# A change to a kernel

A Trainium2 kernel in raw Bass. Each change is traced through the code before it is run; then its result is given, and at the end why.

## The inputs

The reference program's inputs, by name, type and shape:

~~~text
L0_attn_x: float32 [8, 512, 256]
L0_attn_ln_w: float32 [2, 256]
L0_attn_ln_b: float32 [2, 256]
L0_attn_in_proj_w: float32 [2, 1160, 256]
L0_attn_conv_w: float32 [2, 640, 4]
L0_attn_conv_b: float32 [2, 640]
L0_attn_dt_bias: float32 [2, 8]
L0_attn_A_log: float32 [2, 8]
L0_attn_D: float32 [2, 8]
L0_attn_rms_w: float32 [2, 512]
L0_attn_out_proj_w: float32 [2, 256, 512]
L0_ffn_gate_w: float32 [256, 8]
L0_ffn_gate_b: float32 [8]
L0_ffn_w1: float32 [8, 256, 2048]
L0_ffn_b1: float32 [8, 2048]
L0_ffn_w2: float32 [8, 1024, 256]
L0_ffn_b2: float32 [8, 256]
~~~

## The kernel

This version passes the check below. Parts that the changes do not touch are left out, as marked.

~~~python
from contextlib import ExitStack
import concourse.bass as bass
from concourse import mybir
F32 = mybir.dt.float32
F16 = mybir.dt.float16
I32 = mybir.dt.int32
U32 = mybir.dt.uint32
ALU = mybir.AluOpType
ACT = mybir.ActivationFunctionType
AX = mybir.AxisListType
P = 128
NB, T, D = 8, 512, 256
NK = T // P
# ... lines 14 to 22 left out
NE, FF = 8, 1024
# ... lines 24 to 36 left out
NJ = (2 * NTOK) // P + NE - 1
NRUN = NJ
NJ += -NJ % WB
NJT = NJ + WB
# ... lines 41 to 57 left out
MAMBA_UNITS = 2 * NB
# ... lines 59 to 65 left out
        self.eng, self.sem, self.base, self.per, self.n = eng, sem, per * unit, per, 0
# ... lines 67 to 80 left out
        self.first, self.last, self.s3, self.before = first, last, s3, before
# ... lines 82 to 86 left out
class Chunk:
    def __init__(self, st, k):
        ahead = 1 if k == NK else 0
        self.k, self.u = k % NK, st.u + ahead
        self.q = (st.q + ahead) % 2
        self.kq, self.n = k % 2, NK * self.u + self.k
        self.layer = st.next_layer if ahead else st.layer
        self.u6, self.st = (NCOUNT_Z * self.u), st
    def use(self, kind):
        off = USES[f"{kind}{self.k}"]
        if isinstance(self.u, int):
            if self.u == 0 and off < 0:
                off = 0
            if self.u == MAMBA_UNITS - 1 and off == 8:
                off = 7
        return 8 * self.u + off
# ... lines 103 to 118 left out
def build(nc, x, w_in, conv_w, conv_b, ln_w, ln_b, dt_bias, a_log, d_skip, rms_w, w_out,
# ... lines 120 to 127 left out
    with ctx:
        def sb(name, shape, dt=F32):
            return ctx.enter_context(nc.sbuf_tensor(name, shape, dt))
        def sem(name):
            return ctx.enter_context(nc.semaphore(name))
# ... lines 133 to 136 left out
        ones = sb("ones", [P, P])
# ... lines 138 to 148 left out
        lead, lead_top, lead_row = sb("lead", [P, 1]), sb("lead_top", [P, 1]), sb("lead_row", [P, 1])
# ... lines 150 to 182 left out
        hln = carve(2, NK, D)
# ... lines 184 to 187 left out
        wout = carve(2, 2, NCT, D, dt=F16)
        cw, cb = carve(2, NC, TAPS), carve(2, NC)
        lnw, lnb = carve(MAMBA_UNITS + 1, KD), carve(MAMBA_UNITS + 1, KD)
# ... lines 191 to 193 left out
        hres = carve(2, NK, D)
# ... lines 195 to 202 left out
        wout_raw = [carve(NCT, D, peek=True)]
# ... lines 204 to 207 left out
        wout_raw.append(carve(NCT, D, peek=True))
# ... lines 209 to 223 left out
        ob = carve(2, NK, D)
# ... lines 225 to 233 left out
        nt, end, nt_p, turned_nt = carve(NE), carve(NE), carve(NE), carve(NE)
# ... lines 235 to 238 left out
        cmp_ = carve(NJT, NE)
        e_tab, w_eq, w_row, b_row = carve(NJT), carve(WB), carve(WB), carve(WB, D)
# ... lines 241 to 243 left out
        yt = carve(WB, D)
        xq = carve(WB, QW)
        b2a = carve(NE, D)
        cmp_nt = carve(NJT, NE)
        ej, stj, usedj, tmpj = carve(NJT), carve(NJT), carve(NJT), carve(NJT)
        pos_j, is_first, is_lead = carve(NJT), carve(NJT), carve(NJT)
        plan_f = carve(3 * NJT + 2 * NE + WB)
        plan_i = carve(3 * NJT + 2 * NE + WB, dt=I32)
        fst, fmv = carve(NB, LG, 6), carve(NB, LG, 2)
        fve, fsd, frs, fnb = carve(NB, LG), carve(NB, LG), carve(NB, LG), carve(NB, LG)
        total = carve(NTILE, D)
# ... lines 255 to 259 left out
        high = carve(NTILE, D)
        pa = [ctx.enter_context(nc.psum_tensor(f"pa{i}", [P, T], F32)) for i in range(2)]
        pe_ = [ctx.enter_context(nc.psum_tensor(f"pe{i}", [P, T], F32)) for i in range(2)]
        pt = ctx.enter_context(nc.psum_tensor("pt", [P, T], F32))
        pm = ctx.enter_context(nc.psum_tensor("pm", [P, T], F32))
        py = ctx.enter_context(nc.psum_tensor("py", [P, T], F32))
# ... lines 266 to 276 left out
        LATE_TEMPS = routing_temps(py, D)
        LATE_LG, LATE_RK = py[:, 0:NK * NE], pz[:, 0:2 * NK * NE]
        CS, STEP, BTR = pm[:, 0:3 * NK * NH], pm[0:NK * NH, P:2 * P], pm[:, 0:NK * DS]
        OUT = pm[:, T - D:T]
# ... lines 281 to 297 left out
        pt_full, pt_free = sem("pt_full"), sem("pt_free")
# ... lines 299 to 315 left out
        g_ready = sem("g_ready")
        ss_ready = sem("ss_ready")
# ... lines 318 to 330 left out
        oh_ready = sem("oh_ready")
        slot_ready = sem("slot_ready")
        scattered = [sem("scattered0"), sem("scattered1")]
# ... lines 334 to 340 stand in the diff
        bias_in = sem("bias_in")
        xh_ready, x_done = sem("xh_ready"), sem("x_done")
        high0 = sem("high0")
# ... lines 344 to 348 left out
        gh_ready = sem("gh_ready")
# ... lines 350 to 375 left out
        def over_p(ap, k=None):
            return ap.unsqueeze(2).to_broadcast([ap.shape[0], NH, HD])
        block = ctx.enter_context(nc.Block())
        @block.sync
        def _(sp):
# ... lines 381 to 400 left out
            for dst, src in ((lnw, ln_w), (lnb, ln_b)):
                param(dst[:, 0:NB], src[:, 0:1].to_broadcast([P, NB, KD]))
                param(dst[:, NB:2 * NB + 1], src[:, 1:2].to_broadcast([P, NB + 1, KD]))
            param(dtb, dt_bias.unsqueeze(0).to_broadcast([P, 2, NH]))
            param(aneg, a_log.unsqueeze(0).to_broadcast([P, 2, NH]))
            param(dsk, d_skip.unsqueeze(0).to_broadcast([P, 2, NH]))
# ... lines 407 to 410 left out
            param(gb, gate_b.unsqueeze(0).to_broadcast([P, NE]))
# ... lines 412 to 425 left out
            def spread_steps(v, k):
                if v > 0:
                    sp.wait_ge(scan_done, 2 * (NK * (v - 1) + k + 1))
                sp.dma_start(step_b[:, k], step_rows[v % 2, k * NH:(k + 1) * NH].rearrange("h t -> (h t)").unsqueeze(0)
                             .to_broadcast([P, NH * P])).then_inc(step_in[k], 16)
# ... lines 431 to 435 left out
            for u in range(MAMBA_UNITS + 1):
                q = u % 2
                if u < MAMBA_UNITS:
# ... lines 439 to 445 left out
                if u + 1 < MAMBA_UNITS:
# ... lines 447 to 450 left out
                    sp.dma_start(rows(hx, u - 1), hres[:, 1 - q]).then_inc(hx_out[1 - q], 16)
                if 2 <= u < 2 + CLEAR_STEPS:
                    a, b = NTILE + (u - 2) * CLEAR, NTILE + (u - 1) * CLEAR
# ... lines 454 to 468 stand in the diff
                    sp.dma_start(x1_rows[b * T:(b + 1) * T, :].rearrange("(k p) d -> p k d", p=P),
                                 x1b[:, 1 - q, :, 0:D]).then_inc(stored[1 - q], 16)
                if u + 3 <= MAMBA_UNITS:
                    load_hln(u + 3)
                if u + 1 < MAMBA_UNITS:
# ... lines 474 to 479 left out
            def load_rows(i, r):
                row = sp.value_load(plan_i[0:1, bass.ds(WB * i + r, 1)], min_val=0, max_val=DUMMY + (WB - 1) * P)
# ... lines 482 to 491 left out
            sp.wait_ge(cleared, 16 * CLEAR_STEPS)
            for r in range(WB):
# ... lines 494 to 500 stand in the diff
                sp.wait_ge(stored[s], 16 * NB + 16)
            with sp.Fori(1, NGRP) as i:
# ... lines 503 to 512 left out
        def _(pe):
            def fill(st, name, product):
                bank, before = st.fill(name)
                at_least(pe, a_free[bank], before)
# ... lines 517 to 569 left out
            def logits(st, half):
                turned, before = st.fill(f"t{half}")
                pe.wait_ge(a_free[turned], before + 1)
                if st.epilogue:
                    pe.wait_ge(y_free, NK * MAMBA_UNITS)
                    dst, full = LATE_LG, lg_full
                else:
                    bank, before = st.fill("lg")
                    at_least(pe, a_free[bank], before)
# ... lines 579 to 585 left out
            def ranks(st):
                pe.wait_ge(oh_ready, st.u - NB)
                def go(bank):
                    for w, at in ((tri_lt, 0), (ones, NK * NE)):
# ... lines 590 to 597 left out
            def s3_fill(st, name):
                if name in ("t0", "t1"):
                    h_turned(st, int(name[1]))
                elif name == "lg":
# ... lines 602 to 605 left out
            def gate_sums():
                pe.wait_ge(params, 16 * N_PARAMS)
                for d in range(KD):
                    ins = pe.matmul(py[:, 0:NE], ones[:, :], gw[:, d, :], start=(d == 0), stop=(d == KD - 1))
                ins.then_inc(gate_sum, 1)
            def do_fills(st, names):
                for n in names:
                    if n in ONLY3:
                        s3_fill(st, n)
                    else:
                        s1_fill(st, n)
            def chunk_a(c):
# ... lines 618 to 621 left out
                at_least(pe, pt_free, c.use("a"))
# ... lines 623 to 634 left out
            def steps(v, vq):
                pe.wait_ge(a_ready, v + 1)
                at_least(pe, out_free, NK * (v - 1))
                for s, w in enumerate((tri_le, tri_gt, ones)):
# ... lines 639 to 671 left out
            def chunk_c(c):
                pe.wait_ge(g_ready, c.n + 1)
                pe.wait_ge(pt_free, c.use("o"))
# ... lines 675 to 678 left out
            def chunk_d(c):
                pe.wait_ge(pt_free, c.use("o") + 1)
                at_least(pe, out_free, c.n)
                if c.st.first and c.k == 0:
                    pe.wait_ge(prepared, 2)
                if not c.st.last:
                    if c.k == 0:
                        pe.wait_ge(ex_ready, c.u + 2)
                    elif c.k == 1:
                        pe.wait_ge(bs_ready, c.u + 2)
                elif c.k == 0:
                    pe.wait_ge(bs_ready, c.u + 1)
                passes = [(t, ab) for t in range(NCT) for ab in PASSES]
                for n, (t, (a, b)) in enumerate(passes):
                    ins = pe.matmul(OUT, gT[:, c.kq, a, t, :], wout[:, c.layer, b, t, :],
                                    start=(n == 0), stop=(n == len(passes) - 1))
                ins.then_inc(out_full, 1)
            def prologue(st):
# ... lines 697 to 706 left out
                chunk_cb(Chunk(st, NK))
                do_fills(st, ["c3"])
# ... lines 709 to 713 left out
                chunk_a(Chunk(st, NK))
                do_fills(st, ["z3"])
            def first(st):
                c = [Chunk(st, k) for k in range(NK + 1)]
# ... lines 718 to 732 left out
                chunk_d(c[0])
# ... lines 734 to 737 left out
                do_fills(st, ["c3"])
# ... lines 739 to 743 left out
                chunk_d(c[1])
# ... lines 745 to 752 left out
                chunk_d(c[2])
# ... lines 754 to 756 left out
                chunk_d(c[3])
            def plain(st):
                c = [Chunk(st, k) for k in range(NK + 1)]
# ... lines 760 to 775 left out
                chunk_d(c[0])
                chunk_cb(c[2])
                do_fills(st, ["c3"])
# ... lines 779 to 783 left out
                chunk_d(c[1])
# ... lines 785 to 794 left out
                chunk_d(c[2])
# ... lines 796 to 798 left out
                chunk_d(c[3])
            def routed(st):
                c = [Chunk(st, k) for k in range(NK + 1)]
# ... lines 802 to 814 left out
                chunk_d(c[0])
# ... lines 816 to 821 left out
                do_fills(st, ["c3"])
                chunk_s(c[2])
                chunk_a(c[3])
                chunk_d(c[1])
# ... lines 826 to 830 left out
                do_fills(st, ["lg"])
# ... lines 832 to 839 left out
                chunk_d(c[2])
# ... lines 841 to 844 left out
                chunk_d(c[3])
            def final(st):
                c = [Chunk(st, k) for k in range(NK)]
# ... lines 848 to 856 left out
                chunk_y(c[1])
                chunk_d(c[0])
                chunk_a(c[2])
# ... lines 860 to 871 stand in the diff
                chunk_d(c[1])
                chunk_c(c[3])
                chunk_d(c[2])
# ... lines 875 to 882 stand in the diff
                pe.wait_ge(slot_ready, NB - 1)
                pe.wait_ge(m_done, NK * MAMBA_UNITS)
                pe.wait_ge(x_done, 1)
                gate_bank(0, 0, 0, 0)
                turn(0, 1)
# ... lines 888 to 895 left out
            def experts(i):
                v = pe.value_load(plan_i[0:1, bass.ds(i + 2 * NJT, 1)], min_val=0, max_val=2047)
                return [v % 8, (v // 8) % 8, (v // 64) % 8], (v // 512) % 2, v // 1024
            def turn(i, r):
                b = r % WB
                pe.wait_ge(xq_in[b], 16 * (i + (r // WB + 1)))
                at_least(pe, x_done, WB * i + r)
                pe.sem_inc(hop, 1)
                for d in range(KD):
                    ins = pe.transpose(pt[:, d * P:(d + 1) * P], xq[:, b, d * P:(d + 1) * P], ident[:, :])
                ins.then_inc(f_t_full, 1)
            def hidden(i, r, ex_, halves=(0, 1)):
                turn(i, r + 1)
# ... lines 909 to 934 left out
            def result(i, r, p):
                b = r % WB
                pe.wait_ge(o_ready, WB * i + (r + 1))
                for half in range(2):
                    pe.wait_ge(act_done, 2 * (WB * i + r) + half + 1)
                    passes = [(hl, a, f) for f in range(4 * half, 4 * half + 4) for hl, a in ((0, acth), (0, actl), (1, acth))]
                    for n, (hl, a, f) in enumerate(passes):
                        ins = pe.matmul(py[:, 0:D], a[:, b, f, :], part(p, hl, W1N + f * D, D),
# ... lines 943 to 955 left out
            turn(0, 2)
# ... lines 957 to 959 left out
            turn(1, 0)
            products(0, 2, 0, (0, 1))
            result(0, 1, 0)
            turn(1, 1)
            products(1, 0, 0, (0, 1))
            result(0, 2, 0)
            turn(1, 2)
            products(1, 1, 0, (0, 1))
            result(1, 0, 0)
            turn(2, 0)
            products(1, 2, 0, (0,))
            pe.wait_ge(plan_done, 1)
# ... lines 972 to 980 left out
        def _(act_e):
            e = act_e
            def wait_fill(st, name):
                bank, before = st.fill(name)
                e.wait_ge(a_full[bank], before + 1)
                return bank, before
# ... lines 987 to 1003 left out
            def conv_silu(st, c):
                idx, ct, vq = CONV_ORDER.index(c), int(c[1]), 1 - st.q
                mq = (1 - st.q + idx) % 2
                bank, before = st.fill(c)
                e.wait_ge(a_free[bank], before + 1)
# ... lines 1009 to 1033 left out
            def chunk_a(c):
                n, kq = c.n, c.kq
                e.wait_ge(pt_full, c.use("a") + 1)
                at_least(e, xd_ready, n - 1)
                e.activation(xs[:, kq].rearrange("p h d -> p (h d)"), pt[:, :], ACT.Copy).then_inc(pt_free, 1)
            def chunk_c(c):
                kq = c.kq
                e.wait_ge(pt_full, c.use("o") + 1)
                e.activation(gT[:, kq, 0].rearrange("p c t -> p (c t)"), pt[:, :], ACT.Copy, scale=SG).then_inc(gh_ready, 1)
            def squares(c):
                q, n, kq = c.q, c.n, c.kq
                e.wait_ge(g_ready, n + 1)
                at_least(e, ss_ready, n)
                e.activation(junk, g[:, kq].rearrange("p h d -> p (h d)"), ACT.Square, scale=DI ** -0.5,
                             accum_out=ss[:, q, c.k:c.k + 1]).then_inc(ss_ready, 1)
            def chunk_d(c):
                if c.k == 0:
                    e.wait_ge(stored[c.q], 16 * c.st.h + 16)
                e.wait_ge(out_full, c.n + 1)
                e.activation(ob[:, c.q, c.k, :], OUT, ACT.Copy, scale=1.0 / S2).then_inc(out_free, 1)
# ... lines 1054 to 1065 left out
            def root_out(q, first, end_):
                e.wait_ge(ss_ready, NK * (MAMBA_UNITS - 1) + end_)
# ... lines 1068 to 1077 left out
            def x1_apply(st):
                wq = 1 - st.q
                e.wait_ge(r_rs, st.u - NB)
                before = st.h - 1 if wq == 1 else st.h
                e.wait_ge(stored[wq], 16 * before + 16)
                e.wait_ge(scattered[wq], 128 * (before - 4) + 16)
# ... lines 1084 to 1100 left out
            def prologue(st):
# ... lines 1102 to 1113 left out
                conv_first(st, "c3")
# ... lines 1115 to 1118 left out
                conv_silu(st, "c3")
                z_silu(st, 2)
                chunk_a(Chunk(st, NK))
# ... lines 1122 to 1125 left out
            def first(st):
                c = [Chunk(st, k) for k in range(NK + 1)]
# ... lines 1128 to 1139 left out
                chunk_d(c[0])
# ... lines 1141 to 1143 left out
                conv_first(st, "c3")
# ... lines 1145 to 1152 left out
                conv_silu(st, "c3")
# ... lines 1154 to 1157 left out
                chunk_d(c[1])
                ln_out(st, "ln0")
                chunk_c(c[3])
                chunk_d(c[2])
                ln_out(st, "ln1")
                chunk_d(c[3])
                squares(c[3])
                z_silu(st, 3)
            def plain(st):
                c = [Chunk(st, k) for k in range(NK + 1)]
# ... lines 1168 to 1181 left out
                chunk_d(c[0])
                conv_silu(st, "c2")
                conv_first(st, "c3")
# ... lines 1185 to 1189 left out
                chunk_d(c[1])
# ... lines 1191 to 1193 left out
                conv_silu(st, "c3")
# ... lines 1195 to 1199 left out
                chunk_d(c[2])
                chunk_c(c[3])
                squares(c[3])
                chunk_d(c[3])
                z_silu(st, 3)
            def routed(st):
                c = [Chunk(st, k) for k in range(NK + 1)]
# ... lines 1207 to 1216 left out
                chunk_d(c[0])
# ... lines 1218 to 1224 left out
                conv_first(st, "c3")
# ... lines 1226 to 1231 left out
                chunk_d(c[1])
# ... lines 1233 to 1237 left out
                conv_silu(st, "c3")
# ... lines 1239 to 1244 left out
                chunk_d(c[2])
                squares(c[3])
                z_silu(st, 3)
                chunk_d(c[3])
            def final(st):
                c = [Chunk(st, k) for k in range(NK)]
# ... lines 1251 to 1257 left out
                chunk_d(c[0])
# ... lines 1259 to 1268 left out
                chunk_d(c[1])
# ... lines 1270 to 1273 left out
                root_out(c[3].q, 3, NK)
                chunk_d(c[2])
                high_parts(2)
# ... lines 1277 to 1285 stand in the diff
                e.activation(b1v, b1a[:, :, 0:NF], ACT.Copy, scale=S1).then_inc(bias_ready, 1)
                x1_apply(st)
                gap_tanh(st)
            def rows_out(i, r):
                e.wait_ge(f_t_full, WB * i + (r + 1))
                e.activation(xh[:, r % WB].rearrange("p d t -> p (d t)"), pt[:, 0:KD * P], ACT.Copy).then_inc(xh_ready, 1)
# ... lines 1292 to 1322 left out
            def tile(i, r, ex_):
                rows_out(i, r + 1)
# ... lines 1325 to 1330 left out
                e.activation(b_row[:, r], b2a[:, bass.ds(ex_, 1), :].rearrange("p o d -> p (o d)"), ACT.Copy,
                             scale=w_row[:, r:r + 1]).then_inc(b_ready, 1)
            def planned(i, r):
                tile(i, r, e.value_load(plan_i[0:1, bass.ds(WB * i + (r + NJT), 1)], min_val=0, max_val=NE - 1))
            first = e.value_load(at_pos[0:1, 0:1], min_val=0, max_val=NE - 1)
            gate(0, 0, 0, first)
            e.activation(b2a, b2a, ACT.Copy, scale=S1 * S2).then_inc(bias_ready, 1)
            e.wait_ge(bias_ready, 2)
            rows_out(0, 1)
# ... lines 1340 to 1343 left out
            e.activation(b_row[:, 0], b2a[:, bass.ds(first, 1), :].rearrange("p o d -> p (o d)"), ACT.Copy,
# ... lines 1345 to 1349 left out
            e.wait_ge(plan_done, 1)
# ... lines 1351 to 1370 left out
        def _(dve):
# ... lines 1372 to 1385 left out
            def wait_fill(st, name):
                bank, before = st.fill(name)
                dve.wait_ge(a_full[bank], before + 1)
                return bank, before
            def g_low(c):
                dve.wait_ge(gh_ready, c.n + 1)
                dve.scalar_tensor_tensor(gT[:, c.kq, 1].rearrange("p c t -> p (c t)"), pt[:, :], SG,
                                         gT[:, c.kq, 0].rearrange("p c t -> p (c t)"), ALU.mult,
                                         ALU.subtract).then_inc(pt_free, 1)
            def dt_first(st):
# ... lines 1396 to 1398 left out
                ins = dve.scalar_tensor_tensor(dtr, src, 1.0 / S1, dtb[:, l].unsqueeze(1).to_broadcast([P, NK, NH]),
# ... lines 1400 to 1403 left out
            def dt_last(st, ch):
# ... lines 1405 to 1407 left out
                dve.tensor_tensor(a_s[:, vq], dt_s[:, vq], aneg[:, l].unsqueeze(1).to_broadcast([P, NK, NH]),
# ... lines 1409 to 1441 left out
            def scan(c):
                dve.wait_ge(step_in[c.k], 16 * (c.u + 1))
                flat = decay.rearrange("p h t -> p (h t)")
                for h in range(2):
                    at_least(dve, m_done, c.n)
                    dve.tensor_tensor_scan(flat[:, h * T:(h + 1) * T], step_b[:, c.k, h * T:(h + 1) * T], IDENT4[:, :],
                                           0.0, ALU.mult, ALU.add).then_inc(scan_done, 1)
# ... lines 1449 to 1478 left out
            def roots(first, end_, n):
                dve.wait_ge(e_root, n)
                dve.reciprocal(srs[:, first:end_], ssd[:, first:end_]).then_inc(srs_ready, 1)
                dve.wait_ge(srs_ready, MAMBA_UNITS - 1 + n)
            def end_last(st, k):
                wq = 1 - st.q
                dve.wait_ge(hres_in[wq], 16 * st.h)
                dve.wait_ge(out_free, NK * (MAMBA_UNITS - 1) + k + 1)
# ... lines 1487 to 1509 left out
            def s3_stats(st):
                ch = Chain(dve, c_dve3, 12, st.u - (NB + 1))
                wq = 1 - st.q
                dve.wait_ge(h_ready, st.u)
                for k in range(NK):
                    ins = dve.bn_stats(rst6[:, k, :], ob[:, wq, k, :])
                moments(st, ch, ins)
                return ch
            def s3_top(st, ch):
# ... lines 1519 to 1522 left out
                else:
                    bank, before = wait_fill(st, "lg")
# ... lines 1525 to 1552 left out
            def s3_place(st, ch):
# ... lines 1554 to 1558 left out
                else:
                    bank, before = wait_fill(st, "rk")
# ... lines 1561 to 1590 left out
            def choose_lead():
# ... lines 1592 to 1601 left out
                link(dve.tensor_reduce(lead[:, :], lead_pos[:, :], AX.X, ALU.add))
                dve.tensor_scalar(lead_row[:, :], lead[:, :], float(QROWS), None, ALU.mult)
                link(dve.tensor_tensor(lead_pos[:, :], iota_e[:, :], lead_pos[:, :], ALU.subtract))
                dve.tensor_copy(lead_row_i[:, :], lead_row[:, :])
                link(dve.tensor_copy(lead_pos[:, 0:1], lead[:, :]))
                dve.tensor_copy(at_pos[:, :], lead_pos[:, :]).then_inc(lead_ready, 1)
            def prologue(st):
# ... lines 1609 to 1618 left out
                taps(st, "c3", ch1)
                ch1.close()
                scan(Chunk(st, NK))
                chunk_mix(Chunk(st, NK))
                dve.wait_ge(gate_sum, 1)
                for d in range(KD):
                    ins = dve.scalar_tensor_tensor(gwc[:, d, :], py[:, 0:NE], -1.0 / D, gw[:, d, :], ALU.mult, ALU.add)
                ins.then_inc(gate_ready, 1)
            def first(st):
                c = [Chunk(st, k) for k in range(NK + 1)]
                ln_stats(st.u + 2, st.h + 1, st.q)
                dt_first(st)
                scan(c[1])
# ... lines 1632 to 1640 left out
                scan(c[2])
# ... lines 1642 to 1645 left out
                scan(c[3])
# ... lines 1647 to 1651 left out
                taps(st, "c3", ch1)
                ch1.close()
                scan(c[4])
# ... lines 1655 to 1661 left out
            def plain(st):
                c = [Chunk(st, k) for k in range(NK + 1)]
                scan(c[1])
# ... lines 1665 to 1668 left out
                scan(c[2])
# ... lines 1670 to 1684 left out
                taps(st, "c3", ch1)
# ... lines 1686 to 1688 left out
                scan(c[3])
# ... lines 1690 to 1693 left out
                scan(c[4])
                g_low(c[3])
                chunk_mix(c[4])
            def routed(st):
                c = [Chunk(st, k) for k in range(NK + 1)]
                scan(c[1])
# ... lines 1700 to 1709 left out
                ch3 = s3_stats(st)
                chunk_b2(c[1])
                scan(c[2])
# ... lines 1713 to 1719 left out
                taps(st, "c3", ch1)
                ch1.close()
                scan(c[3])
# ... lines 1723 to 1727 left out
                s3_top(st, ch3)
                g_low(c[2])
                chunk_b2(c[3])
                s3_place(st, ch3)
                scan(c[4])
                g_low(c[3])
                chunk_mix(c[4])
            def final(st):
                c = [Chunk(st, k) for k in range(NK)]
                scan(c[1])
                chunk_b2(c[0])
# ... lines 1739 to 1752 stand in the diff
                chunk_b2(c[2])
                chunk_b1(c[3])
                chunk_mix(c[3])
                s3_top(st, ch3)
                g_low(c[2])
                low_parts(0)
                chunk_b2(c[3])
                s3_place(st, ch3)
                low_parts(1)
            def epilogue(st):
                roots(0, 3, 1)
                end_last(st, 0)
                end_last(st, 1)
                g_low(Chunk(st.before, NK - 1))
# ... lines 1767 to 1780 stand in the diff
                dve.wait_ge(xh_ready, WB * i + (r + 1))
                dve.tensor_tensor(xl[:, r % WB].rearrange("p d t -> p (d t)"), pt[:, 0:KD * P],
                                  xh[:, r % WB].rearrange("p d t -> p (d t)"), ALU.subtract).then_inc(x_done, 1)
            def weigh_rows(i, r, expert):
                j, b = WB * i + r, r % WB
                dve.wait_ge(xq_in[b], 16 * (i + (r // WB + 1)))
                dve.sem_inc(hop, 1)
                dve.scalar_tensor_tensor(w_eq[:, b:b + 1], xq[:, b, E_MIN:E_MIN + 1], expert,
                                         xq[:, b, W_MORE:W_MORE + 1], ALU.is_equal, ALU.mult).then_inc(w_half, 1)
                dve.wait_ge(w_half, j + 1)
                dve.tensor_tensor(w_row[:, b:b + 1], w_eq[:, b:b + 1], xq[:, b, W_OTHER:W_OTHER + 1],
                                  ALU.add).then_inc(w_ready, 1)
            def low_parts(n):
                dve.wait_ge(high0, n + 1)
                for a, b, scale in quarter(n):
                    ins = dve.scalar_tensor_tensor(w_split[:, 0, 1, a:b], w_raw[:, a:b], scale, w_split[:, 0, 0, a:b],
                                                   ALU.mult, ALU.subtract)
                if n == 3:
                    ins.then_inc(w_have, 1)
# ... lines 1800 to 1829 left out
            def step(ins):
                at[0] += 1
                ins.then_inc(c_plan, 1)
                dve.wait_ge(c_plan, at[0])
            def cells(ap, n=NJT):
                return ap.unsqueeze(2).to_broadcast([1, n, NE])
            jr, jd = jrow[0:1, :], jdum[0:1, :]
            row_f, e_f = plan_f[0:1, 0:NJT], plan_f[0:1, NJT:2 * NJT]
            par_f = plan_f[0:1, 2 * NJT:3 * NJT]
            NG = NJT // WB
            number, odd = pos_j[0:1].rearrange("p (g r) -> p g r", r=WB), ej[0:1].rearrange("p (g r) -> p g r", r=WB)
            packed = par_f[:, 0:NG]
            def count_tiles():
# ... lines 1843 to 1845 left out
                step(dve.tensor_tensor(tcmp, cnt.unsqueeze(2).to_broadcast([P, NE, NTILE]),
                                       j128.unsqueeze(1).to_broadcast([P, NE, NTILE]), ALU.is_gt))
            def tiles_by_place():
                step(dve.tensor_reduce(nt, tcmp, AX.X, ALU.add))
                step(dve.tensor_tensor(turned_nt, lead_mask[:, :], nt, ALU.mult))
                step(dve.tensor_reduce(nt_lead, turned_nt, AX.X, ALU.add))
                step(dve.tensor_tensor(nt_more, nt[:, 0:1], nt_lead, ALU.subtract))
# ... lines 1853 to 1861 stand in the diff
                step(dve.tensor_reduce(pos_j, cmp_[:, :, 0:NE - 1], AX.X, ALU.add))
            def experts_of_tiles():
                dve.tensor_scalar(is_first, pos_j, 0.0, lead[:, 0:1], ALU.is_equal, ALU.mult)
                step(dve.tensor_scalar(is_lead, pos_j, lead[:, 0:1], lead[:, 0:1], ALU.is_equal, ALU.mult))
                step(dve.tensor_tensor(e_tab, pos_j, is_first, ALU.add))
                step(dve.tensor_tensor(e_tab, e_tab, is_lead, ALU.subtract))
                dve.tensor_copy(e_f, e_tab[0:1, :])
                dve.tensor_scalar(usedj[0:1], cmp_[0:1, :, NE - 1], -1.0, 1.0, ALU.mult, ALU.add)
            def starts_of_tiles():
                step(dve.tensor_tensor(cmp_nt[0:1], cmp_[0:1], nt_p[0:1].unsqueeze(1).to_broadcast([1, NJT, NE]), ALU.mult))
                dve.tensor_reduce(stj[0:1], cmp_nt[0:1], AX.X, ALU.add)
            def parities():
                step(dve.tensor_tensor(cmp_[0:1], cmp_[0:1], sign[0:1, :].unsqueeze(1).to_broadcast([1, NJT, NE]), ALU.mult))
# ... lines 1875 to 1882 left out
            def rows_of_tiles():
                step(dve.tensor_tensor(tmpj[0:1], jr, stj[0:1], ALU.subtract))
                step(dve.tensor_scalar(tmpj[0:1], tmpj[0:1], float(P), None, ALU.mult))
# ... lines 1886 to 1899 stand in the diff
                step(dve.tensor_reduce(first_row, starts_e, AX.X, ALU.add))
                step(dve.tensor_tensor(starts_e, starts, starts_e, ALU.subtract))
                step(dve.tensor_copy(starts_e[:, 0:1], first_row))
# ... lines 1903 to 1905 left out
            def rows_of_pick(s):
                step(dve.tensor_tensor(behind, route[:, :, s].unsqueeze(2).to_broadcast([P, NTILE, NE - 1]),
                                       qbase[:, 1:NE].unsqueeze(1).to_broadcast([P, NTILE, NE - 1]), ALU.is_ge))
                step(dve.tensor_tensor(behind, behind, moved.unsqueeze(1).to_broadcast([P, NTILE, NE - 1]), ALU.mult))
# ... lines 1910 to 1916 left out
            def tiles_needed():
# ... lines 1918 to 1920 left out
                step(dve.tensor_tensor(cmp7[0:1], n7[0:1].unsqueeze(2).to_broadcast([1, NB, NTILE]),
                                       j128[0:1].unsqueeze(1).to_broadcast([1, NB, NTILE]), ALU.is_gt))
                step(dve.tensor_reduce(t7[0:1], cmp7[0:1], AX.X, ALU.add))
                step(dve.tensor_scalar(t7[0:1], t7[0:1], end[0:1, NE - 2:NE - 1], None, ALU.add))
            def turns_needed():
                step(dve.tensor_tensor(cmpj[0:1], jrow[0:1, 0:NJ].unsqueeze(1).to_broadcast([1, NB, NJ]),
                                       t7[0:1].unsqueeze(2).to_broadcast([1, NB, NJ]), ALU.is_lt))
# ... lines 1928 to 1949 left out
            def first_half(i, r, ex_, expert):
                rows_low(i, r + 1)
                gated(i, r, 0, ex_)
                weigh_rows(i, r + 1, expert)
# ... lines 1954 to 1960 left out
            def planned(i, r):
                tile(i, r, dve.value_load(plan_i[0:1, bass.ds(WB * i + (r + NJT), 1)], min_val=0, max_val=NE - 1),
                     e_tab[:, bass.ds(WB * i + r + 1, 1)])
            def result(i, r, first):
# ... lines 1965 to 1970 left out
                dve.scalar_tensor_tensor(yt[:, b], py[:, 0:D], w_row[:, b:b + 1], b_row[:, b],
                                         ALU.mult, ALU.add).then_inc(o_ready, 1)
            dve.wait_ge(bias_ready, 1)
            first = dve.value_load(at_pos[0:1, 0:1], min_val=0, max_val=NE - 1)
            mine = lead[:, 0:1]
            first_half(0, 0, first, mine)
# ... lines 1977 to 2002 stand in the diff
            rows_moved()
            planned(2, 0)
            result(1, 2, False)
# ... lines 2006 to 2058 left out
        def _(pool):
# ... lines 2060 to 2069 left out
            next_(pool.memset(ones[:, :], 1.0))
# ... lines 2071 to 2073 left out
            pool.iota(jrow_i[:, :], [[1, NJT]], base=0, channel_multiplier=0)
            next_(pool.iota(jdum_i[:, :], [[0, NJT // WB], [P, WB]], base=DUMMY, channel_multiplier=0))
# ... lines 2076 to 2082 left out
            pool.affine_select(out=tri_le[:, :], in_=ones[:, :], compare_op=ALU.is_ge, fill=0.0, base=0,
                               pattern=[[1, P]], channel_multiplier=-1)
            pool.affine_select(out=tri_lt[:, :], in_=ones[:, :], compare_op=ALU.is_gt, fill=0.0, base=0,
                               pattern=[[1, P]], channel_multiplier=-1)
            pool.affine_select(out=tri_gt[:, :], in_=ones[:, :], compare_op=ALU.is_gt, fill=0.0, base=0,
                               pattern=[[-1, P]], channel_multiplier=1)
            next_(pool.affine_select(out=ident[:, :], in_=ones[:, :], compare_op=ALU.is_equal, fill=0.0, base=0,
                                     pattern=[[-1, P]], channel_multiplier=1))
            pool.sem_inc(consts, 1)
            def by_head(ap):
                return ap.unsqueeze(2).to_broadcast([ap.shape[0], NH, HD])
# ... lines 2094 to 2116 left out
            def link(ins, done, before):
                ins.then_inc(done, 1)
                pool.wait_ge(done, before + 1)
            def u_low(w, wq, st, name):
                (bank, before), d = st.fill(name), int(name[2])
                pool.wait_ge(a_free[bank], before + 1)
# ... lines 2123 to 2129 left out
            def end(st):
                pool.wait_ge(ss_ready, 4 * st.u)
# ... lines 2132 to 2138 left out
            def rsqrt_x1(st):
                pool.wait_ge(r_var, st.u - NB)
                at_least(pool, x1_ready, st.u - (NB + 1))
                link(pool.tensor_tensor(rrs, rve, half_neg[:, :], ALU.pow), r_pow, st.u - (NB + 1))
                pool.tensor_tensor(rnb, rnm, rrs, ALU.mult).then_inc(r_rs, 1)
# ... lines 2144 to 2153 left out
            def scatter_before(st, first, end_):
                if st.s3 and not (isinstance(st.u, int) and st.u == NB + 1):
                    scatter(st.u - NB - 2, st.q, first, end_)
            def x_dt(c):
                q, n, k, kq = c.q, c.n, c.k, c.kq
                pool.wait_ge(pt_free, c.use("a") + 1)
                at_least(pool, y_full, n - 1)
                pool.tensor_tensor(dtx[:, kq], xs[:, kq], by_head(dt_s[:, q, k]), ALU.mult).then_inc(dtx_ready, 1)
            def x_w(c):
                q, k, kq, u6 = c.q, c.k, c.kq, c.u6
                pool.wait_ge(pt_free, c.use("a") + 1)
# ... lines 2165 to 2167 left out
            def x_d(c):
                n, kq = c.n, c.kq
                at_least(pool, y_free, n - 1)
                pool.tensor_tensor(xd[:, kq], xs[:, kq], by_head(dsk[:, c.layer]), ALU.mult).then_inc(xd_ready, 1)
# ... lines 2172 to 2176 left out
            def add_xd(c):
                pool.wait_ge(z_free, c.u6 + 2 * c.k)
                pool.wait_ge(xd_ready, c.n + 1)
                pool.tensor_tensor(y1[:, c.kq], y1[:, c.kq], xd[:, c.kq], ALU.add).then_inc(ysum_ready, 1)
            def gated(c):
                n, k, kq = c.n, c.k, c.kq
                pool.wait_ge(y_free, n + 1)
                at_least(pool, ss_ready, n - 1)
                before = {0: -1, 1: 1, 2: 3, 3: 5}[k]
                if isinstance(c.u, int) and c.u == 0 and k < 2:
                    before = 0
                at_least(pool, pt_free, 8 * c.u + before if before or k >= 2 else 0)
                pool.tensor_tensor(g[:, kq], y2[:, kq], zs[:, c.q, k].rearrange("p (h d) -> p h d", h=NH),
                                   ALU.mult).then_inc(g_ready, 1)
            def prologue(st):
# ... lines 2192 to 2194 left out
                x_w(Chunk(st, NK))
                u_low(1, 1, st, "ln0n")
                u_low(1, 1, st, "ln1n")
                x_dt(Chunk(st, NK))
                x_d(Chunk(st, NK))
            def first(st):
                c = [Chunk(st, k) for k in range(NK + 1)]
# ... lines 2202 to 2204 left out
                scatter_before(st, 0, 1)
                scatter_before(st, 1, 2)
                x_d(c[1])
                x_dt(c[2])
                x_w(c[2])
                add_xd(c[1])
                scatter_before(st, 2, 3)
                rsqrt_ln(st.u + 2)
                scatter_before(st, 3, 4)
                gated(c[1])
                scatter_before(st, 4, 5)
                old_state(c[1])
                x_d(c[2])
                add_xd(c[2])
                x_dt(c[3])
                gated(c[2])
                scatter_before(st, 5, 6)
                old_state(c[2])
                x_d(c[3])
                add_xd(c[3])
                x_w(c[4])
                gated(c[3])
                scatter_before(st, 6, 7)
# ... lines 2228 to 2230 left out
                x_d(c[4])
                scatter_before(st, 7, 8)
            def plain(st):
                c = [Chunk(st, k) for k in range(NK + 1)]
                scatter_before(st, 0, 1)
                x_w(c[1])
                scatter_before(st, 1, 2)
                scatter_before(st, 2, 3)
                old_state(c[1])
                end(st)
                scatter_before(st, 3, 4)
                gated(c[0])
                x_dt(c[1])
                x_d(c[1])
                add_xd(c[1])
# ... lines 2246 to 2250 left out
                x_d(c[2])
                rsqrt_ln(st.u + 2)
                add_xd(c[2])
                scatter_before(st, 4, 5)
                gated(c[2])
                x_dt(c[3])
                x_d(c[3])
                add_xd(c[3])
                gated(c[3])
                scatter_before(st, 5, 6)
                u_low(st.u + 2, st.q, st, "ln0")
                u_low(st.u + 2, st.q, st, "ln1")
                scatter_before(st, 6, 7)
                x_dt(c[4])
                x_w(c[4])
                x_d(c[4])
                scatter_before(st, 7, 8)
            def routed(st):
                c = [Chunk(st, k) for k in range(NK + 1)]
                end(st)
                scatter_before(st, 0, 1)
                scatter_before(st, 1, 2)
                scatter_before(st, 2, 3)
# ... lines 2274 to 2276 left out
                scatter_before(st, 3, 4)
                x_d(c[1])
                old_state(c[1])
                add_xd(c[1])
# ... lines 2281 to 2283 left out
                scatter_before(st, 4, 5)
                rsqrt_x1(st)
                x_dt(c[2])
                x_d(c[2])
                scatter_before(st, 5, 6)
                add_xd(c[2])
                x_dt(c[3])
                x_d(c[3])
                gated(c[2])
                rsqrt_ln(st.u + 2)
                scatter_before(st, 6, 7)
                scatter_before(st, 7, 8)
                add_xd(c[3])
# ... lines 2297 to 2299 left out
                x_d(c[4])
                u_low(st.u + 2, st.q, st, "ln0")
                u_low(st.u + 2, st.q, st, "ln1")
            def final(st):
                c = [Chunk(st, k) for k in range(NK)]
                end(st)
# ... lines 2306 to 2332 stand in the diff
            rsqrt_ln(0)
            schedule(pool, prologue, first, plain, routed, final, epilogue)
            for e in range(1, NE):
                if e == 1:
# ... lines 2337 to 2342 stand in the diff
                    pool.wait_ge(o_ready, end_e + 1)
                    pool.sem_inc(hop, 1)
                pool.wait_ge(w_raw_in, 64 * (e + 1))
# ... lines 2346 to 2354 left out
            for s in range(WB):
                at = 3 * NJT + 2 * NE + s
                wait_tiles(s, pool.value_load(plan_i[0:1, at:at + 1], min_val=1, max_val=NJ // WB))
# ... lines 2358 to 2370 left out
def kernel(**inputs):
# ... lines 2372 to 2382 left out
    laid = {
# ... lines 2384 to 2398 left out
        "b2": get("ffn_b2"),
# ... lines 2400 to 2406 left out
    args.append(nc.dram_tensor("out_0", (NTOK, D), F32, kind="ExternalOutput").ap())
    build(nc, *args)
    r = _run(nc, [arrays], core_ids=[0])
    return r.results[0]["out_0"].reshape(NB, T, D)
~~~

## The check

Each version is built for the chip and then run in the instruction-level simulator with its race detector on. The run must end, and the outputs must be finite and agree with the reference within bounds. A version can fail by a data race, a semaphore race, a deadlock, NaN or inf, wrong values, a read of memory that it has not written, or a refusal by the build. The simulator fills memory that was never written with NaN and refuses most reads of bytes that still belong to an earlier tile.

## Change 1, to the kernel above

~~~diff
--- before.py
+++ after.py
@@ -334,7 +334,7 @@
         c_dve1, c_dve2, c_dve3 = sem("c_dve1"), sem("c_dve2"), sem("c_dve3")
         c_act, c_prep, c_pool = sem("c_act"), sem("c_prep"), sem("c_pool")
         hop = sem("hop")
-        plan_done = sem("plan_done")
+        rows_done, plan_done = sem("rows_done"), sem("plan_done")
         padded = sem("padded")
         w_raw_in = sem("w_raw_in")
         w_have = sem("w_have")
@@ -454,15 +454,15 @@
                     sp.dma_start(answer[a * P:b * P, :].rearrange("(j p) d -> p j d", p=P),
                                  zeros[:, 0:D].unsqueeze(1).to_broadcast([P, CLEAR, D])).then_inc(cleared, 16)
                 if u == MAMBA_UNITS:
-                    sp.wait_ge(ss_ready, NK * MAMBA_UNITS)
+                    sp.wait_ge(g_ready, NK * MAMBA_UNITS)
                     sp.dma_start(b1a, b1).then_inc(bias_in, 16)
-                    sp.dma_start(b2a, b2.unsqueeze(0).to_broadcast([P, NE, D])).then_inc(bias_in, 16)
                     sp.wait_ge(lead_ready, 1)
                     for s in range(2):
                         sp.wait_ge(scattered[s], 16 * 2 * NK * (BEFORE_LEAD // 2) + 16)
                     first = sp.value_load(lead_row_i[0:1, 0:1], min_val=0, max_val=(NE - 1) * QROWS)
                     for j in range(WB):
                         lead_rows(first, j)
+                    sp.dma_start(b2a, b2.unsqueeze(0).to_broadcast([P, NE, D])).then_inc(bias_in, 16)
                 if u > NB:
                     b = u - 1 - NB
                     sp.wait_ge(x1_ready, b + 1)
@@ -494,7 +494,7 @@
                 sp.wait_ge(w_ready, r + 1)
                 lead_rows(first, WB + r)
                 answer_out(0, r)
-            sp.wait_ge(plan_done, 1)
+            sp.wait_ge(rows_done, 1)
             sp.wait_ge(padded, 16 * NE)
             sp.wait_ge(late_rows, 16 * 2 * NK * 2)
             for s in range(2):
@@ -860,12 +860,12 @@
                 chunk_s(c[1])
                 chunk_cb(c[3])
                 chunk_z(c[2])
-                do_fills(st, ["lg"])
                 chunk_c(c[1])
                 chunk_s(c[2])
                 chunk_y(c[2])
                 chunk_a(c[3])
                 chunk_z(c[3])
+                do_fills(st, ["lg"])
                 chunk_c(c[2])
                 chunk_y(c[3])
                 do_fills(st, ["rk"])
@@ -875,8 +875,10 @@
             def epilogue(st):
                 h_turned(st, 0)
                 logits(st, 0)
-                chunk_d(Chunk(st.before, NK - 1))
+                c3 = Chunk(st.before, NK - 1)
+                pe.wait_ge(pt_free, c3.use("o") + 1)
                 turn(0, 0)
+                chunk_d(c3)
                 h_turned(st, 1)
                 logits(st, 1)
                 pe.wait_ge(w_have, 1)
@@ -1277,9 +1279,9 @@
             def epilogue(st):
                 h_out(st, 0)
                 high_parts(3)
+                rows_out(0, 0)
                 chunk_d(Chunk(st.before, NK - 1))
                 h_out(st, 1)
-                rows_out(0, 0)
                 root_x1(st)
                 e.preload_act_table_set("silu_and_others")
                 e.wait_ge(bias_in, 32)
@@ -1739,14 +1741,14 @@
                 chunk_mix(c[1])
                 choose_lead()
                 end_add(st)
-                scan(c[2])
                 chunk_b1(c[1])
                 g_low(c[0])
+                scan(c[2])
                 chunk_mix(c[2])
-                ch3 = s3_stats(st)
                 chunk_b2(c[1])
                 next_state(c[1])
                 chunk_b1(c[2])
+                ch3 = s3_stats(st)
                 scan(c[3])
                 g_low(c[1])
                 next_state(c[2])
@@ -1767,14 +1769,14 @@
                 end_last(st, 2)
                 stats_last(st, 0)
                 low_parts(2)
+                low_parts(3)
+                rows_low(0, 0)
+                weigh_rows(0, 0, lead[:, 0:1])
                 roots(3, NK, 2)
                 end_last(st, 3)
                 ch3 = Chain(dve, c_dve3, 12, NB - 1)
                 moments(st, ch3, stats_last(st, 1))
                 root_rows(st)
-                low_parts(3)
-                rows_low(0, 0)
-                weigh_rows(0, 0, lead[:, 0:1])
                 s3_top(st, ch3)
                 s3_place(st, ch3)
             def rows_low(i, r):
@@ -1853,9 +1855,7 @@
                 step(dve.scalar_tensor_tensor(nt_p, lead_mask[:, :], nt_more, nt, ALU.mult, ALU.add))
                 step(dve.tensor_copy(nt_p[:, 0:1], nt_lead))
             def ends_of_places():
-                step(dve.tensor_copy(end[:, 0:1], nt_p[:, 0:1]))
-                for e in range(1, NE):
-                    step(dve.tensor_tensor(end[:, e:e + 1], end[:, e - 1:e], nt_p[:, e:e + 1], ALU.add))
+                step(dve.tensor_tensor_scan(end, ones[:, 0:NE], nt_p, 0.0, ALU.mult, ALU.add))
             def places():
                 step(dve.tensor_tensor(cmp_, jrow[:, :].unsqueeze(2).to_broadcast([P, NJT, NE]),
                                        end.unsqueeze(1).to_broadcast([P, NJT, NE]), ALU.is_ge))
@@ -1886,14 +1886,15 @@
                 step(dve.scalar_tensor_tensor(tmpj[0:1], e_f, float(QROWS), tmpj[0:1], ALU.mult, ALU.add))
                 step(dve.tensor_tensor(tmpj[0:1], tmpj[0:1], jd, ALU.subtract))
                 step(dve.tensor_tensor(tmpj[0:1], tmpj[0:1], usedj[0:1], ALU.mult))
-                dve.tensor_copy(plan_f[0:1, 3 * NJT + NE:3 * NJT + 2 * NE], end[0:1, :])
                 step(dve.tensor_tensor(row_f, tmpj[0:1], jd, ALU.add))
+                dve.tensor_copy(plan_i[0:1, 0:NJT], row_f).then_inc(rows_done, 1)
             def plan_out():
                 step(dve.tensor_tensor(usedj[0:1, 0:NJ], jrow[0:1, 0:NJ], end[0:1, NE - 2:NE - 1].to_broadcast([1, NJ]),
                                        ALU.is_lt))
                 step(dve.tensor_reduce(plan_f[0:1, 3 * NJT + 2 * NE:], usedj[0:1, 0:NJ].rearrange("p (g r) -> p r g", r=WB),
                                        AX.X, ALU.add))
-                dve.tensor_copy(plan_i[0:1, :], plan_f[0:1, :]).then_inc(plan_done, 1)
+                step(dve.tensor_copy(plan_f[0:1, 3 * NJT + NE:3 * NJT + 2 * NE], end[0:1, :]))
+                dve.tensor_copy(plan_i[0:1, NJT:], plan_f[0:1, NJT:]).then_inc(plan_done, 1)
             def rows_moved():
                 step(dve.tensor_tensor(starts, end, nt_p, ALU.subtract))
                 step(dve.tensor_tensor(starts_e, lead_mask[:, :], starts, ALU.mult))
@@ -1977,26 +1978,26 @@
             count_tiles()
             second_half(0, 0, first)
             tiles_by_place()
+            ends_of_places()
             first_half(0, 1, first, mine)
-            ends_of_places()
+            places()
             second_half(0, 1, first)
             result(0, 0, True)
-            places()
+            experts_of_tiles()
             first_half(0, 2, first, mine)
-            experts_of_tiles()
+            starts_of_tiles()
             second_half(0, 2, first)
             result(0, 1, True)
-            starts_of_tiles()
+            rows_of_tiles()
             first_half(1, 0, first, mine)
             parities()
             second_half(1, 0, first)
             result(0, 2, True)
             words()
             first_half(1, 1, first, mine)
-            rows_of_tiles()
+            plan_out()
             second_half(1, 1, first)
             result(1, 0, False)
-            plan_out()
             first_half(1, 2, first, e_tab[:, NLEAD:NLEAD + 1])
             second_half(1, 2, first)
             result(1, 1, False)
@@ -2306,27 +2307,26 @@
                 gated(c[0])
                 x_w(c[1])
                 x_dt(c[1])
+                x_d(c[1])
+                add_xd(c[1])
                 old_state(c[1])
                 first_weights()
-                scatter_before(st, 0, 1)
-                scatter_before(st, 1, 3)
-                x_d(c[1])
-                add_xd(c[1])
-                rsqrt_x1(st)
-                scatter_before(st, 3, 4)
                 x_dt(c[2])
                 gated(c[1])
                 x_w(c[2])
                 x_d(c[2])
                 old_state(c[2])
+                rsqrt_x1(st)
                 add_xd(c[2])
+                scatter_before(st, 0, 2)
                 gated(c[2])
                 x_dt(c[3])
                 x_d(c[3])
+                scatter_before(st, 2, 3)
                 add_xd(c[3])
-                scatter_before(st, 4, 7)
+                scatter_before(st, 3, 6)
                 gated(c[3])
-                scatter_before(st, 7, 8)
+                scatter_before(st, 6, 8)
             def epilogue(st):
                 scatter(NB - 2, 0, 0, 2 * NK)
                 scatter(NB - 1, 1, 0, 2 * NK)
@@ -2337,6 +2337,8 @@
                     pool.wait_ge(w_have, 1)
                 load_weights(e)
                 if e == 1:
+                    pool.wait_ge(rows_done, 1)
+                if e == 2:
                     pool.wait_ge(plan_done, 1)
                 if e >= 2:
                     end_e = pool.value_load(plan_i[0:1, 3 * NJT + NE + e - 2:3 * NJT + NE + e - 1], min_val=0, max_val=NJ)
~~~

### Trace

1. The hunks in order.
 - New semaphore `rows_done`.
 - SP at u=16: `b1a` waits on `g_ready` instead of `ss_ready`, and `b2a` is issued after the lead rows into `xq`.
 - SP waits `rows_done` before the group loop.
 - PE final: the `lg` fill goes after `chunk_z(c[3])`.
 - PE epilogue: `turn(0, 0)` (bank `pt`) goes ahead of `chunk_d(c3)` (bank `pm`), with an added `pt_free` wait.
 - ACT epilogue: `rows_out(0, 0)` goes ahead of `chunk_d`.
 - DVE final: `scan(c[2])` and `s3_stats` move later.
 - DVE epilogue: `low_parts(3)`, `rows_low` and `weigh_rows` move earlier.
 - `ends_of_places` becomes one scan into `end`.
 - `plan_i` is written in two pieces, and the planning calls are redistributed.
 - Pool final: `x_d`/`add_xd`, `rsqrt_x1` and the scatters move. Pool weights: `rows_done` at e=1, `plan_done` at e=2.

2. Does the scan compute the old ends? `tensor_tensor_scan(end, ones[:, 0:NE], nt_p, 0.0, mult, add)` gives state = 1*state + nt_p[e]. With nt_p = 3,2,0 this yields 3,5,5, as the eight adds did. `ones` is fp32 [P,P], filled by Pool's memset before `consts`, and `end` and `nt_p` are [P,8]. The last write of `nt_p` is inside `step`, and the scan is stepped too. Values and ordering hold.

3. Is every read piece of `plan_i` written before its reader? `rows_of_tiles` steps `row_f`, copies to 0:NJT and increments `rows_done` to 1. SP's `load_rows` indexes WB*i+r, inside that piece. PE reads from 2*NJT, ACT from NJT and Pool from 3*NJT+NE. `plan_out` steps the `end` copy into `plan_f`, then copies NJT: and increments `plan_done`. Pool's first load is at e=2, after its `plan_done` wait. At e=1 it has no printed read of the plan. The two writes are disjoint, so SP reading rows during the second copy touches other bytes.

4. Inputs of `rows_of_tiles`, now ahead of `parities` and `words`: `stj` from `starts_of_tiles`, and `e_f` and `usedj` from `experts_of_tiles`. The last two writes carry no step, but `step` on `cmp_nt` follows them. `plan_out` overwrites `usedj` only after `row_f` has used it. `parities` changes `cmp_` in place after the `cmp_nt` product has read it. The row values stay the same.

5. Is `stj` settled before its read? Its reduce is unstepped. Formerly `first_half(1, 0)` came between, with `dve.wait_ge(w_half, j + 1)` as a self-wait. Now `second_half(0, 2)` and `result(0, 1)` come between. The Trainium skill says the DRAIN does not make a same-engine read after write safe, but one intervening DVE op removed the stale read on the chip. The detector needs an ordering edge. The edge would be a wait in `second_half`, whose lines are left out. The printed tail, `scalar_tensor_tensor(yt...)` with `o_ready`, is a real intervening op but no self-wait. PE's half wait on `act_done` for both `acth` and `actl` points at a hand-off that has the engines wait on one another. This stays a residual risk, with no fault shown.

6. `turn(0, 0)` against the last use of `pt`. Chunk 3 of unit 15 uses `pt` at `use("o")`: ACT reads it and increments `gh_ready`, then `g_low` waits for that, reads it and increments `pt_free`. The added `pe.wait_ge(pt_free, c3.use("o") + 1)` is the wait `chunk_d` begins with. Both reads are therefore over before the transpose writes. `chunk_d` writes `OUT` in `pm`, another bank. This one closes.

7. Could the moved rows form a cycle? ACT runs `h_out(0)`, `high_parts(3)`, then `rows_out(0,0)` waits f_t_full>=1. PE gives it after `h_turned(0)`, `logits(0)` and `turn`, which needs xq_in[0]>=16. Formerly `h_turned(0)` also ran ahead of the last `chunk_d`, so it cannot need chunk 3's output. SP loads the rows after `g_ready` = 64, `lead_ready` and the scatter counts, with no epilogue work from PE, ACT or DVE required by the printed lines. DVE's `low_parts(3)` waits high0>=4, given by `high_parts(3)` before `rows_out`. `rows_low` waits xh_ready>=1, given by `rows_out`. ACT then evacuates chunk 3 and DVE reaches `end_last(st, 3)`. No edge turns back.

8. DVE final. `scan(c[2])` now directly precedes `chunk_mix(c[2])`. The prologue has the same adjacent pair for one chunk, so the mix body must order itself. The scan still waits m_done >= c.n before overwriting `decay`. `s3_stats` reads `ob[:, 0]` (q=1, wq=0), which no `chunk_d` of unit 15 writes.

9. PE `lg` in final. The operations it passes (`chunk_c`, `chunk_s`, `chunk_y`, `chunk_a`, `chunk_z`) are not fills, so the sequence behind `st.fill` remains lg then rk. DVE's reader `s3_top` is after `chunk_b2(c[2])` and `chunk_b1(c[3])`, which need the `chunk_y(c[2])` and `chunk_z(c[3])` that PE now issues before `lg`. No inversion.

10. Pool final. Can `add_xd(c[1])` before `old_state(c[1])` block? It waits z_free >= u6+2. `first` runs `add_xd(c[1])` before `gated(c[1])` and `old_state(c[1])`, so that count does not require the old state. DVE reaches `chunk_b1(c[1])` after `end_add`, fed by Pool's `end(st)` at the start. `rsqrt_x1` now follows `old_state(c[2])`. ACT's place for `x1_apply` in final is left out; its chunk 2 feeders cannot be placed against it. The scatter pieces are 0-2, 2-3, 3-6, 6-8: all eight once. Epilogue `x1_apply` asks scattered[1] >= 128*3+16, met by batch 5 at the end.

11. `b1a` and `xq` now start after `gated(c[3])`, not after `squares(c[3])`. What loses protection is `g`, `junk` and late ACT and PE reads. Whether `b1a`, `b2a` or `xq` lies over them depends on the carve bases, which are left out. Likewise for `xh` over `gT`, which PE reads after `turn`. `bias_in` still reaches 32 before `b1v` is made, since both DMAs precede the x1 store on SP. No printed line shows an overlap.

12. Weighing. Arithmetic, counts and waits hold in all printed lines, with no cycle found. The riskiest new accesses are the early `b1a`/`xq` writes under `g_ready` and the `stj` read. The first is ordered by g_ready = 64 after Pool, and through y_free after DVE. The forecast is a pass, with a data race as the main alternative.

Verdict before the run: it passes the check (chance of passing: 66 in 100).

### Result

The version passed the check.

## Why change 1 passed

A near version failed with a data race:

~~~text
PsumBankConflict: PSUM bank conflict (core 0): PE WRITE(pt) and the earlier DVE READ(pt) both use PSUM bank 4, partitions 0-31, and nothing orders them: the earlier instruction is DVE instruction #1305 and engine PE is only synchronized with DVE instructions through #1304.
[cut]
~~~

From that version to this one:

~~~diff
--- before.py
+++ after.py
@@ -876,6 +876,8 @@
                 h_turned(st, 0)
                 logits(st, 0)
+                c3 = Chunk(st.before, NK - 1)
+                pe.wait_ge(pt_free, c3.use("o") + 1)
                 turn(0, 0)
-                chunk_d(Chunk(st.before, NK - 1))
+                chunk_d(c3)
                 h_turned(st, 1)
                 logits(st, 1)
~~~

The version passes, and the trace finds why at its most exposed place. In the PE epilogue `turn(0, 0)` now writes `pt` before the last `chunk_d`, while chunk 3 of the last unit is still being read out of `pt`: ACT's `chunk_c` first, then DVE's `g_low`, which waits on `gh_ready` and then increments `pt_free`. The line that keeps this right is `pe.wait_ge(pt_free, c3.use("o") + 1)`.

Before the change that wait came from the first line of `chunk_d`, which stood ahead of `turn(0, 0)`. The near version also ran `turn(0, 0)` first, but without the new wait. Its message reports a PE write of `pt` against a DVE read of `pt` in PSUM bank 4, with PE synchronized only through #1304 and the read being #1305. `pt` is the fifth PSUM tensor, so bank 4 fits. The message names no source line; #1305 is likely the `g_low` of chunk 3.

The deciding rule comes from the message, and the Trainium skill's PSUM page agrees: two engines on one bank and quadrant must be ordered. The new wait adds no cycle in the printed lines, since that `g_low` stands before `end_last(st, 2)` and `end_last(st, 3)`, the calls that need the last two outputs.

On a chip. No chip run of this version is shown, and a pass in the simulator leaves that open.

The trace in hindsight. The forecast was right. Step 6 decided it: it names the `pt` readers, the increment and the added wait. One step is false. Step 2 says "as the eight adds did"; the removed code has one copy and seven adds, from `range(1, NE)` with `NE` = 8. Its result 3,5,5 still holds. Step 5 leaned on the unprinted body of `second_half`, and steps 8, 10 and 11 on left-out mix code, the place of `x1_apply` and the carve bases. The pass settles the `stj` doubt and the early `b1a` and `xq` writes for the checker only.

To carry over. When a PE write to a PSUM bank is moved ahead of a call whose first line waits for that bank's readers, check that the same wait, with the same count, or another that orders PE after those readers, now stands before the moved write.
